# A change to a kernel

A Trainium2 kernel in raw Bass. Each change is traced through the code before it is run; then its result is given, and at the end why.

## The inputs

From the reference program:

~~~python
kernel_name = 'mk_adaln_d1_jaxref_r4_1663d6'
~~~

The reference program's inputs, by name, type and shape:

~~~text
L0_attn_hidden_states: float32 [2, 2048, 512]
L0_attn_in_proj_w: float32 [2048, 512]
L0_attn_conv_w: float32 [1024, 1, 4]
L0_attn_conv_b: float32 [1024]
L0_attn_x_proj_w: float32 [160, 1024]
L0_attn_dt_proj_w: float32 [1024, 128]
L0_attn_dt_proj_b: float32 [1024]
L0_attn_A_log: float32 [1024, 16]
L0_attn_D: float32 [1024]
L0_attn_out_proj_w: float32 [512, 1024]
L0_ffn_factors: float32 [8, 512, 512]
L0_ffn_bias: float32 [512]
L0_c: float32 [2, 512]
L0_wmod: float32 [512, 3072]
~~~

## The kernel

This version passes the check below. Parts that the changes do not touch are left out, as marked.

~~~python
# ... lines 1 to 4 stand in the diff
F32 = mybir.dt.float32
ALU = mybir.AluOpType
ACT = mybir.ActivationFunctionType
P = 128
BATCH, SEQ, DIM = 2, 2048, 512
E, N, TAPS, RANK_DT = 1024, 16, 4, 128
RANK = 8
EPS = 1e-5
ROWS = 256
LB = ROWS // P
CHUNKS = BATCH * SEQ // ROWS
KD = DIM // P
KE = E // P
PAIRS = KE // 2
UNITS = N * PAIRS
STEPS = UNITS // 2
BANKS = 3
QUAD = 4
QUADS = UNITS // QUAD
UB_RING = 3
D_RING = 4
P_RING = 8
U_PAIRS = 3
# ... lines 28 to 36 stand in the diff
STAGED = [0, 1, 2, 5, 3, 4]
MODS = 6
A_JOBS, A_FREES, C_JOBS = (6, 6), 4, 7
NORMS = 2 + LB
def wait(eng, sem, value):
    if value > 0:
        eng.wait_ge(sem, value)
def parts(unit):
    return unit // N, unit % N
def quad_of(unit):
# ... lines 47 to 77 stand in the diff
    x_rows = x.rearrange("b (n t p) d -> b n p t d", t=LB, p=P)
    out_rows = out.rearrange("b (n t p) d -> b n p t d", t=LB, p=P)
    xp_v = xp_t.rearrange("(k p) r -> p k r", p=P)
# ... lines 81 to 87 stand in the diff
            return ctx.enter_context(nc.sbuf_tensor(name, shape, F32))
        def bank(name):
            return ctx.enter_context(nc.psum_tensor(name, [P, 512], F32))
        def sem(name):
            return ctx.enter_context(nc.semaphore(name))
        win_h = [sb(f"win_h{i}", [P, KD, P]) for i in range(H_TILES)]
        win_z = [sb(f"win_z{i}", [P, KD, P]) for i in range(Z_TILES)]
        xp = sb("xp", [P, KE, RANK_DT + 2 * N])
        dtw = sb("dtw", [P, E])
        wo = sb("wo", [P, KE, DIM])
        ffn = sb("ffn", [P, KD, DIM])
        ga = sb("ga", [P, BATCH, DIM])
        gb = sb("gb", [P, BATCH, DIM])
        ident = sb("ident", [P, P])
# ... lines 102 to 104 left out
        mods = sb("mods", [P, 4, KD, BATCH])
# ... lines 106 to 108 left out
        small = sb("small", [P, 2, LB])
        ones_row = sb("ones_row", [1, P])
        bias_row = sb("bias_row", [1, DIM])
        xa = sb("xa", [P, LB, DIM])
        hT = [sb(f"hT{i}", [P, KD, ROWS]) for i in range(2)]
# ... lines 114 to 117 left out
        tanh_s = sb("tanh_s", [P, 512])
# ... lines 119 to 129 left out
        state_p = sb("state_p", [P, P_RING, 2, ROWS])
        sc_d = sb("sc_d", [P, D_RING, 2, ROWS])
        skipped = sb("skipped", [P, 2, 2, ROWS])
        carry = [sb(f"carry{i}", [P, N, KE]) for i in range(BATCH)]
        seam = [sb(f"seam{i}", [P, N, PAIRS]) for i in range(2)]
        y_rows = sb("y_rows", [P, LB, E])
        xc = sb("xc", [P, LB, DIM])
        yg = sb("yg", [P, KE, ROWS])
        z2 = pre_z[:, 0:LB * DIM].rearrange("p (t d) -> p t d", t=LB)
        h2T = xa[:, :, :].rearrange("p t d -> p (t d)").rearrange("p (k r) -> p k r", k=KD)
        stat_c = sb("stat_c", [P, LB, 6])
        mv_c = sb("mv_c", [P, LB, 2])
        nrm_c = sb("nrm_c", [P, 2, LB])
# ... lines 143 to 147 left out
        bank_a = [bank(f"bank_a{i}") for i in range(2)]
        bank_c = [bank(f"bank_c{i}") for i in range(2)]
        ub_made, decay_made, scanned = sem("ub_made"), sem("decay_made"), sem("scanned")
        turned_d, turned_p = sem("turned_d"), sem("turned_p")
        multiplied, pooled, carried = sem("multiplied"), sem("pooled"), sem("carried")
        skip_turned, y_copied = sem("skip_turned"), sem("y_copied")
        ub_product, seam_decay, seam_made, seam_zeroed = sem("ub_product"), sem("seam_decay"), sem("seam_made"), sem("seam_zeroed")
        a_full = [sem(f"a_full{i}") for i in range(2)]
        a_free = [sem(f"a_free{i}") for i in range(2)]
        c_full = [sem(f"c_full{i}") for i in range(2)]
        c_free = [sem(f"c_free{i}") for i in range(2)]
        xa_loaded, bn_a, stats_a, norm_a, z_a = sem("xa_loaded"), sem("bn_a"), sem("stats_a"), sem("norm_a"), sem("z_a")
        pre_made, tap_done, tanh_h_made, skip_made = sem("pre_made"), sem("tap_done"), sem("tanh_h_made"), sem("skip_made")
        pair_read = sem("pair_read")
        dt_made, u_made = sem("dt_made"), sem("u_made")
        h_loaded = [sem(f"h_loaded{i}") for i in range(H_TILES)]
        z_loaded = [sem(f"z_loaded{i}") for i in range(Z_TILES)]
        h_used, z_used = sem("h_used"), sem("z_used")
        bc_stored, h_copied = sem("bc_stored"), sem("h_copied")
        b_loaded = [sem(f"b_loaded{i}") for i in range(2)]
        c_loaded = [sem(f"c_loaded{i}") for i in range(2)]
        fac_added = sem("fac_added")
        xc_loaded, bn_c, stats_c, norm_c, z_c = sem("xc_loaded"), sem("bn_c"), sem("stats_c"), sem("norm_c"), sem("z_c")
        tanh_g_made, o_scaled, f_scaled, out_stored = sem("tanh_g_made"), sem("o_scaled"), sem("f_scaled"), sem("out_stored")
        small_loaded, xp_loaded, late_loaded = sem("small_loaded"), sem("xp_loaded"), sem("late_loaded")
        stage_loaded = [sem(f"stage_loaded{i}") for i in range(2)]
# ... lines 174 to 180 stand in the diff
                one_round(c, c % 2, (c + 1) // 2 if c + 1 < CHUNKS else None, (c - 1) // 2 if c else None)
        @block.sync
        def _(sp):
            def load_stage(j):
                if j >= 2:
                    sp.wait_ge(stage_used[j % 2], j // 2)
                sp.dma_start(staged[j % 2], wmod_v[STAGED[j]]).then_inc(stage_loaded[j % 2], 16)
            def store_bc(c, par):
                sp.wait_ge(a_free[1], A_FREES * c + 4)
                sp.dma_start(bc_dram[par].rearrange("i (n r) -> (i n) r", n=N), bc_s[:, :]).then_inc(bc_stored, 16)
            def load_b(c, par, h):
                if c:
                    sp.wait_ge(ub_made, QUADS * c - 2 * (1 - h))
                sp.wait_ge(bc_stored, 16 * c + 16)
                n0 = h * N // 2
                src = bc_dram[par, 0:1, n0 * ROWS:(n0 + N // 2) * ROWS].to_broadcast([P, N * ROWS // 2])
                sp.dma_start(b_all[:, n0:n0 + N // 2, :].rearrange("p n r -> p (n r)"), src).then_inc(b_loaded[h], 16)
            def load_c(c, par, h):
# ... lines 199 to 203 left out
                src = bc_dram[par, 1:2, n0 * ROWS:(n0 + N // 2) * ROWS].to_broadcast([P, N * ROWS // 2])
                sp.dma_start(c_all[:, n0:n0 + N // 2, :].rearrange("p n r -> p (n r)"), src).then_inc(c_loaded[h], 16)
            def load_h(c, m):
# ... lines 207 to 209 left out
                if i >= H_TILES:
                    (c0, m0) = divmod(i - H_TILES, KE)
                    if m0 % 2:
                        sp.wait_ge(a_full[m0 // 2 % 2], A_JOBS[m0 // 2 % 2] * c0 + 2 + m0 // 4)
                    else:
                        sp.wait_ge(h_used, PAIRS * c0 + m0 // 2 + 1)
                sp.dma_start(win_h[i % H_TILES][:, :, :], win_m[m]).then_inc(h_loaded[i % H_TILES], 16)
            def load_z(c, m):
# ... lines 218 to 224 stand in the diff
                sp.dma_start(win_z[i % Z_TILES][:, :, :], win_m[KE + m]).then_inc(z_loaded[i % Z_TILES], 16)
            sp.dma_start(ch[:, :, :], chan).then_inc(small_loaded, 16)
            sp.dma_start(cond[:, :, :], cond_t).then_inc(small_loaded, 16)
            sp.dma_start(xa[:, :, :], x_rows[0, 0]).then_inc(xa_loaded, 16)
            load_stage(0)
# ... lines 230 to 232 left out
            sp.dma_start(xp[:, :, :], xp_v).then_inc(xp_loaded, 16)
            sp.dma_start(dtw[:, :], dt_t).then_inc(xp_loaded, 16)
# ... lines 235 to 253 left out
            def one_round(c, par, la, lc):
# ... lines 255 to 281 left out
                    load_c(c + 1, 1 - par, 0)
                for m in (5, 6):
                    load_z(c, m)
            def store_out(c, par, lc):
                for t in range(LB):
# ... lines 287 to 299 stand in the diff
            pool.memset(ident[:, :], 1.0).then_inc(ident_set, 1)
            pool.wait_ge(ident_set, 1)
            pool.affine_select(out=ident[:, :], in_=ident[:, :], compare_op=ALU.is_equal, fill=0.0, base=0,
                               pattern=[[-1, P]], channel_multiplier=1).then_inc(consts_made, 1)
            for i, value in enumerate((-0.5, EPS)):
                last = pool.memset(small[:, i, :], value)
# ... lines 306 to 310 left out
            pool.memset(ones_row[:, :], 1.0).then_inc(consts_made, 1)
            pool.wait_ge(ident_set, 2)
            def deviations(c, mv, nrm, done, normed, used):
                pool.wait_ge(done, c + 1)
                wait(pool, used, c)
                pool.tensor_tensor(nrm[:, 0, :], mv[:, :, 1], small[:, 1, :], ALU.add).then_inc(normed, 1)
                pool.wait_ge(normed, NORMS * c + 1)
                pool.tensor_tensor(nrm[:, 0, :], nrm[:, 0, :], small[:, 0, :], ALU.pow).then_inc(normed, 1)
            def norm_before(c):
                deviations(c, mv_a, nrm_a, stats_a, norm_a, z_a)
            def norm_after(c):
                deviations(c, mv_c, nrm_c, stats_c, norm_c, z_c)
            def make_u(c, q):
                pair, k = PAIRS * c + q, slice(2 * q, 2 * q + 2)
                pool.wait_ge(dt_made, pair + 1)
# ... lines 326 to 332 stand in the diff
                c, g = quad // QUADS, quad % QUADS
                q, n, slot = QUAD * g // N, QUAD * g % N, quad % UB_RING
                if n == 0:
                    pool.wait_ge(u_made, PAIRS * c + q + 1)
                if q == 0 and n % (N // 2) == 0:
                    pool.wait_ge(b_loaded[2 * n // N], 16 * c + 16)
                wait(pool, scanned, QUAD * (quad - UB_RING + 1))
                pool.tensor_tensor(ub[:, slot, :, :, :],
                                   u[:, (PAIRS * c + q) % U_PAIRS, :, :].unsqueeze(1).to_broadcast([P, QUAD, 2, ROWS]),
                                   b_all[:, n:n + QUAD, :].unsqueeze(2).to_broadcast([P, QUAD, 2, ROWS]),
                                   ALU.mult).then_inc(ub_product, 1)
# ... lines 344 to 347 left out
                first = ub[:, slot, :, 1, 0]
                pool.tensor_tensor(first, first, seam[c % 2][:, n:n + QUAD, q], ALU.add).then_inc(ub_made, 1)
            def multiply_c(quad):
                c, g = quad // QUADS, quad % QUADS
                n = QUAD * g % N
                if g < N // QUAD:
# ... lines 354 to 360 stand in the diff
            def add_factor(r):
                pool.wait_ge(late_loaded, 48)
                wait(pool, fac_added, 16 * (r - 1))
                pool.dma_start(ffn[:, :, :], fac_v[r], accum_op=ALU.add).then_inc(fac_added, 16)
            norm_before(0)
# ... lines 366 to 368 left out
            def one_round(c, par, la, lc):
                for g in range(QUADS):
# ... lines 371 to 375 left out
                    if quad + UB_RING - 1 < QUADS * CHUNKS:
                        make_ub(quad + UB_RING - 1)
                    multiply_c(quad)
                    if g in (0, 2, 3):
                        make_u(c, max(g, 1))
                    if c == 0 and 3 <= g < 3 + RANK - 1:
                        add_factor(g - 2)
# ... lines 383 to 395 stand in the diff
                    dst = kept[:, n, 2 * q:2 * q + 2]
                else:
# ... lines 398 to 404 stand in the diff
                pair, n = parts(unit)
                bk = decay[bank_of[unit]]
                if n == 0:
                    act.wait_ge(dt_made, pair + 1)
                if unit >= BANKS:
                    before = freed_as[unit - BANKS]
                    keep_carry(before)
                    if on_dve(before):
                        act.activation(bk[:, ROWS:ROWS + 1], ident[:, 0:1], ACT.Copy, scale=0.0)
                        act.wait_ge(carried, carries_after(before))
# ... lines 415 to 419 left out
            def normalize(c, nrm, src, dst, chain, done):
                act.wait_ge(chain, NORMS * c + NORMS)
                for t in range(LB):
                    last = act.activation(dst[:, t, :], src[:, t, :], ACT.Identity,
                                          bias=nrm[:, 1, t:t + 1], scale=nrm[:, 0, t:t + 1])
                last.then_inc(done, 1)
            def modulate(src, dst, j, b, shift, scale):
                for i in range(2):
                    k = 2 * j + i
                    last = act.activation(dst[:, k, :], src[:, i * ROWS:(i + 1) * ROWS], ACT.Identity,
                                          bias=mods[:, shift, k, b:b + 1], scale=mods[:, scale, k, b:b + 1])
# ... lines 431 to 438 left out
            def copy_h(c, par, q):
                i, bk = q % 2, bank_a[q % 2]
                h = bk[:, :].rearrange("p (j r) -> p j r", j=2)
                pair = slice(2 * q, 2 * q + 2)
# ... lines 443 to 453 left out
                for j in range(2):
                    e = 2 * q + j
                    last = act.activation(h[:, j, :], h[:, j, :], ACT.Identity,
                                          bias=conv[:, e, TAPS:TAPS + 1], scale=conv[:, e, TAPS - 1:TAPS])
# ... lines 458 to 465 left out
            def skip(c, q):
                pair = PAIRS * c + q
# ... lines 468 to 489 left out
            def soft_dt(c, q):
                pair = PAIRS * c + q
                act.wait_ge(a_full[q % 2], A_JOBS[q % 2] * c + 5 + q // 2)
                wait(act, u_made, pair - DT_PAIRS + 1)
                wait(act, decay_made, N * (pair - DT_PAIRS + 1))
                for j in range(2):
                    e, src = 2 * q + j, bank_a[q % 2][:, j * ROWS:(j + 1) * ROWS]
                    last = act.activation(dt[:, pair % DT_PAIRS, j, :], src, ACT.Softplus, bias=ch[:, e, DT_B:DT_B + 1])
                last.then_inc(dt_made, 1)
            def seam_decays(c, par):
                act.wait_ge(dt_made, PAIRS * c + PAIRS)
                wait(act, ub_made, QUADS * (c - 1))
                for q in range(PAIRS):
                    e, slot = 2 * q + 1, (PAIRS * c + q) % DT_PAIRS
                    last = act.activation(seam[par][:, :, q], decay_rate[:, e, :], ACT.Exp, scale=dt[:, slot, 1, 0:1])
                last.then_inc(seam_decay, 1)
# ... lines 506 to 518 stand in the diff
                normalize(c, nrm_c, xc, z2, norm_c, z_c)
            def modulate_after(c, par, j):
                act.wait_ge(c_full[j], C_JOBS * c + 6)
                if j == 0 and c < CHUNKS - 2:
                    act.wait_ge(a_full[0], A_JOBS[0] * (c + 2) + 1)
                    act.wait_ge(a_full[1], A_JOBS[1] * (c + 2) + 1)
                modulate(bank_c[j], h2T, j, par, SB, CB).then_inc(c_free[j], 1)
            def rows_absolute(i):
                act.wait_ge(stage_used[i], 2)
                wait(act, rows_made, BATCH * i)
# ... lines 529 to 553 left out
            def one_round(c, par, la, lc):
                for s in range(STEPS):
                    step = STEPS * c + s
                    pair = 2 * step // N
# ... lines 558 to 591 left out
                            seam_decays(c + 1, 1 - par)
                    if lc is not None:
                        if s in (1, 3, 5):
                            tanh_gate(c - 1, {1: 1, 3: 2, 5: 3}[s])
                        if s == 20:
                            z_after(c - 1)
# ... lines 598 to 615 stand in the diff
                pe.wait_ge(skip_made, pair + 1)
                wait(pe, y_copied, pair)
                for j in range(2):
                    for t in range(LB):
                        at = (2 * t + j) * P
                        last = pe.matmul(y_bank[:, at:at + P], skipped[:, pair % 2, j, t * P:(t + 1) * P], ident[:, :],
                                         start=(j == 0 and t == 0), stop=False, is_transpose=True, skip_group_check=True)
                last.then_inc(skip_turned, 1)
            def turn_state(tile, last_of_pair):
                for j in range(2):
                    for t in range(LB):
                        at = (2 * t + j) * P
                        last = pe.matmul(y_bank[:, at:at + P], tile[:, j, t * P:(t + 1) * P], ident[:, :],
                                         start=False, stop=last_of_pair, is_transpose=True, skip_group_check=True)
                return last
            def turn_on_dve(unit):
                if on_dve(unit):
                    i = products_after(unit)
                    pe.wait_ge(multiplied, i)
# ... lines 635 to 641 stand in the diff
            def turn_states(step):
                quad = step // 2
                first = quad % (N // QUAD) == 0
                if step % 2 and quad:
                    turn_on_pool(quad - 1)
                if step % 2 and first:
                    turn_skip(quad // (N // QUAD))
# ... lines 649 to 663 left out
            def project_in(dst, tile, hTc, j):
                for k in range(KD):
                    last = pe.matmul(dst[:, j * ROWS:(j + 1) * ROWS], tile[:, k, :], hTc[:, k, :],
                                     start=(k == 0), stop=(k == KD - 1))
                return last
# ... lines 669 to 702 left out
            def project_gate(c, par, q, j):
                if j == 0:
                    wait(pe, c_free[q % 2], C_JOBS * c + q // 2)
                i = KE * c + 2 * q + j
                pe.wait_ge(z_loaded[i % Z_TILES], 16 * (i // Z_TILES + 1))
                last = project_in(bank_c[q % 2], win_z[i % Z_TILES], hT[par], j)
                last.then_inc(c_full[q % 2] if j else z_used, 1)
            def turn_sums(c, q):
                pe.wait_ge(y_copied, PAIRS * c + q + 1)
                pe.wait_ge(c_free[q % 2], C_JOBS * c + 2 + q // 2)
                for j in range(2):
                    for t in range(LB):
                        m = 2 * q + j
                        last = pe.transpose(bank_c[q % 2][:, j * ROWS + t * P:j * ROWS + (t + 1) * P],
                                            y_rows[:, t, m * P:(m + 1) * P], ident[:, :])
                last.then_inc(c_full[q % 2], 1)
            def project_out(c, t, q):
                if q == 0:
                    pe.wait_ge(c_free[t], C_JOBS * c + 4)
                pe.wait_ge(c_free[q % 2], C_JOBS * c + 3 + q // 2)
                for k in (2 * q, 2 * q + 1):
                    last = pe.matmul(bank_c[t][:, :], yg[:, k, t * P:(t + 1) * P], wo[:, k, :],
                                     start=(k == 0), stop=(k == KE - 1))
                if t == LB - 1 and q < PAIRS - 1:
                    last.then_inc(pair_read, 1)
                if q == PAIRS - 1:
                    last.then_inc(c_full[t], 1)
            def turn_z(c, j):
                pe.wait_ge(z_c, c + 1)
                pe.wait_ge(c_free[j], C_JOBS * c + 5)
                for i in range(2):
                    for t in range(LB):
                        k = 2 * j + i
                        last = pe.transpose(bank_c[j][:, i * ROWS + t * P:i * ROWS + (t + 1) * P],
                                            z2[:, t, k * P:(k + 1) * P], ident[:, :])
                last.then_inc(c_full[j], 1)
            def ffn_bias(c, t):
                pe.wait_ge(c_free[0], C_JOBS * c + 6)
                pe.wait_ge(c_free[1], C_JOBS * c + 6)
                pe.matmul(bank_c[t][:, :], ones_row[:, :], bias_row[:, :], start=True, stop=False)
            def project_ffn(c, t, ks):
                for k in ks:
                    last = pe.matmul(bank_c[t][:, :], h2T[:, k, t * P:(t + 1) * P], ffn[:, k, :],
# ... lines 746 to 751 stand in the diff
                    pe.wait_ge(mods_made, j // 4 * 2 + 1)
                if j == 4:
                    pe.wait_ge(rows_made, 2 * BATCH)
                for m in range(KD):
                    for k in range(KD):
                        last = pe.matmul(bank_c[0][:, m * BATCH:(m + 1) * BATCH], staged[j % 2][:, k, m * P:(m + 1) * P],
                                         cond_h[:, k, :], start=(k == 0), stop=(k == KD - 1))
# ... lines 759 to 786 left out
            def one_round(c, par, la, lc):
                for s in range(STEPS):
# ... lines 789 to 822 left out
                    if lc is not None:
# ... lines 824 to 841 left out
                        if s == 23:
                            project_ffn(c - 1, 0, (3,))
                        if s == 24:
                            ffn_bias(c - 1, 1)
                            project_ffn(c - 1, 1, (0,))
                        if s == 25:
# ... lines 848 to 874 stand in the diff
                quad, i = quad_of(unit)
                pair, n = parts(unit)
                q, carried_in = pair % PAIRS, carry[pair // PAIRS % 2]
                bk = decay[bank_of[unit]]
                dve.wait_ge(decay_made, unit + 1)
                if i == 0:
                    dve.wait_ge(ub_made, quad + 1)
# ... lines 882 to 890 stand in the diff
            def multiply_c(unit):
                if not on_dve(unit):
                    return
                n, i, bk = unit % N, products_after(unit) - 1, decay[bank_of[unit]]
                if unit % UNITS < N:
                    dve.wait_ge(c_loaded[2 * n // N], 16 * (unit // UNITS) + 16)
                wait(dve, turned_d, i - D_RING + 1)
                dve.wait_ge(scanned, unit + 1)
                dve.tensor_tensor(sc_d[:, i % D_RING, :, :], bk[:, :].rearrange("p (j r) -> p j r", j=2),
                                  c_all[:, n:n + 1, :].to_broadcast([P, 2, ROWS]), ALU.mult).then_inc(multiplied, 1)
            def stats(c, src, stat, bn, used):
                wait(dve, used, c)
# ... lines 903 to 905 left out
            def means(c, stat, mv, bn, done, normed):
                dve.wait_ge(bn, c + 1)
                wait(dve, normed, NORMS * c)
                for t in range(LB):
                    last = dve.bn_aggr(mv[:, t, :], stat[:, t, :])
                last.then_inc(done, 1)
            def shifts(c, mv, nrm, normed):
                dve.wait_ge(normed, NORMS * c + 2)
                for t in range(LB):
                    dve.tensor_scalar(nrm[:, 1, t:t + 1], mv[:, t, 0:1], nrm[:, 0, t:t + 1], -1.0,
                                      ALU.mult, ALU.mult).then_inc(normed, 1)
# ... lines 917 to 919 left out
            def taps(c, q):
                bk = bank_a[q % 2]
                dve.wait_ge(pre_made, PAIRS * c + q + 1)
                for k in range(TAPS - 1):
                    for j in range(2):
                        e, part = 2 * q + j, bk[:, j * ROWS:(j + 1) * ROWS]
                        if k:
                            dve.wait_ge(tap_done, 6 * (4 * c + q) + 2 * (k - 1) + j + 1)
                        dve.scalar_tensor_tensor(out=part, in0=pre[q % 2][:, j, k:k + ROWS], scalar=conv[:, e, k:k + 1],
                                                 in1=part, op0=ALU.mult, op1=ALU.add).then_inc(tap_done, 1)
            def silu_before(c, q):
                dve.wait_ge(tanh_h_made, PAIRS * c + q + 1)
                wait(dve, skip_made, PAIRS * (c - 1) + q + 1)
                wait(dve, u_made, PAIRS * (c - 1) + q + 1)
                dve.scalar_tensor_tensor(out=hc[:, 2 * q:2 * q + 2, :].rearrange("p k r -> p (k r)"), in0=tanh_s[:, :],
                                         scalar=1.0, in1=bank_a[q % 2][:, :], op0=ALU.add,
                                         op1=ALU.mult).then_inc(a_free[q % 2], 1)
            def silu_gate(c, q):
                if q == 0 and c:
                    dve.wait_ge(c_full[1], C_JOBS * (c - 1) + 5)
                dve.wait_ge(tanh_g_made, PAIRS * c + q + 1)
# ... lines 941 to 946 stand in the diff
                dve.tensor_tensor(part, bank_c[q % 2][:, :], part, ALU.mult).then_inc(c_free[q % 2], 1)
            def residual_mixer(c, par, t):
                if t == 0:
                    dve.wait_ge(xc_loaded, 16 * c + 16)
                dve.wait_ge(c_full[t], C_JOBS * c + 5)
                dve.tensor_tensor(bank_c[t][:, :], bank_c[t][:, :], ga[:, par, :], ALU.mult).then_inc(o_scaled, 1)
                dve.wait_ge(o_scaled, LB * c + t + 1)
                dve.tensor_tensor(xc[:, t, :], bank_c[t][:, :], xc[:, t, :], ALU.add).then_inc(c_free[t], 1)
            def stats_after(c):
                dve.wait_ge(c_free[0], C_JOBS * c + 5)
                dve.wait_ge(c_free[1], C_JOBS * c + 5)
                stats(c, xc, stat_c, bn_c, stats_c)
            def scale_ffn(c, par, t):
                dve.wait_ge(c_full[t], C_JOBS * c + 7)
                dve.tensor_tensor(bank_c[t][:, :], bank_c[t][:, :], gb[:, par, :], ALU.mult).then_inc(f_scaled, 1)
                dve.wait_ge(f_scaled, LB * c + t + 1)
                dve.tensor_tensor(xc[:, t, :], bank_c[t][:, :], xc[:, t, :], ALU.add).then_inc(c_free[t], 1)
            def copy_mods(j, kind):
                dve.wait_ge(stage_used[j % 2], j // 2 + 1)
                dst = mods[:, kind, :, :].rearrange("p k b -> p (k b)")
# ... lines 967 to 1004 left out
            def one_round(c, par, la, lc):
                for s in range(STEPS):
# ... lines 1007 to 1032 left out
                    if lc is not None:
# ... lines 1034 to 1043 left out
                        if s in (26, 27):
                            scale_ffn(c - 1, 1 - par, s - 26)
                    if la is not None:
                        if s == 31 and c + 2 < CHUNKS:
                            stats_before(c + 2)
                        if s in (10, 12, 15, 17):
# ... lines 1050 to 1070 stand in the diff
    from concourse.bass_utils import run_bass_kernel_spmd
    def tiles(a):
        a = np.asarray(a)
        return a.reshape(a.shape[0] // P, P, -1).transpose(1, 0, 2)
    at = {k.removeprefix("L0_"): np.asarray(v) for k, v in inputs.items()}
# ... lines 1076 to 1088 left out
~~~

## The check

Each version is built for the chip and then run in the instruction-level simulator with its race detector on. The run must end, and the outputs must be finite and agree with the reference within bounds. A version can fail by a data race, a semaphore race, a deadlock, NaN or inf, wrong values, a read of memory that it has not written, or a refusal by the build. The simulator fills memory that was never written with NaN and refuses most reads of bytes that still belong to an earlier tile.

## Change 1, to the kernel above

~~~diff
--- before.py
+++ after.py
@@ -1,4 +1,5 @@
 from contextlib import ExitStack
+import itertools
 import math
 import concourse.bass as bass
 from concourse import mybir
@@ -28,9 +29,11 @@
 H_TILES, Z_TILES = 3, 3
 DT_PAIRS = 5
 ON_POOL = (2, 2, 2, 2, 3, 2, 3, 3, 3, 2, 2, 1, 2, 1, 1, 1)
+FIRST_POOL = (2, 1, 1, 1, 1, 1, 2, 2, 2, 2, 2, 1, 2, 1, 1, 1)
+LAST_POOL = (2, 2, 2, 2, 1, 2, 1, 2, 1, 2, 1, 2, 1, 2, 1, 1)
+POOLED = FIRST_POOL + ON_POOL * (CHUNKS - 2) + LAST_POOL
 EARLY = (46, 54)
-PRODUCTS = UNITS - sum(ON_POOL)
-CARRIES = PRODUCTS + QUADS
+FINAL = CHUNKS - 1
 CONV_B, DT_B, SKIP, A_AT = TAPS, TAPS + 1, TAPS + 2, TAPS + 3
 CHAN = A_AT + N
 SA, CA, SB, CB = range(4)
@@ -47,31 +50,40 @@
     return unit // QUAD, unit % QUAD
 def on_dve(unit):
     quad, i = quad_of(unit)
-    return i < QUAD - ON_POOL[quad % QUADS]
+    return i < QUAD - POOLED[quad]
+def freed_at(unit):
+    if not on_dve(unit):
+        return unit
+    return unit + (0.6 if unit % UNITS in EARLY else 1.5)
+def count(flags):
+    return list(itertools.accumulate(int(flag) for flag in flags))
+ALL_UNITS = range(UNITS * CHUNKS)
+DVE_COUNT = count(on_dve(u) for u in ALL_UNITS)
+FREED = sorted(ALL_UNITS, key=freed_at)
+CARRIED_COUNT = dict(zip(FREED, count(on_dve(u) or u % QUAD == QUAD - 1 for u in FREED)))
 def products_after(unit):
-    c, left = unit // UNITS, unit % UNITS + 1
-    return PRODUCTS * c + sum(on_dve(u) for u in range(left))
+    return DVE_COUNT[unit]
 def carries_after(unit):
-    c, u = unit // UNITS, unit % UNITS
-    order = sorted(range(UNITS), key=freed_at)
-    return CARRIES * c + sum(on_dve(v) or v % QUAD == QUAD - 1 for v in order[:order.index(u) + 1])
-def freed_at(u):
-    return u + (0 if not on_dve(u) else 0.6 if u in EARLY else 1.5)
-def freed(i):
-    c, i = i // UNITS, i % UNITS
-    return UNITS * c + sorted(range(UNITS), key=freed_at)[i]
+    return CARRIED_COUNT[unit]
 def bank_table():
-    order = [freed(i) for i in range(UNITS * CHUNKS)]
     banks = []
-    for unit in range(UNITS * CHUNKS):
-        banks.append(unit if unit < BANKS else banks[order[unit - BANKS]])
-    return banks, order
-def first_slot(quad):
-    return sum(ON_POOL[:quad % QUADS]) % P_RING
+    for unit in ALL_UNITS:
+        banks.append(unit if unit < BANKS else banks[FREED[unit - BANKS]])
+    return banks
+def slot_table():
+    slots, slot = [], 0
+    for k in POOLED:
+        if slot + k > P_RING:
+            slot = 0
+        slots.append(slot)
+        slot += k
+    return slots
+FIRST_SLOT = slot_table()
+def slots_of(quad):
+    return range(FIRST_SLOT[quad], FIRST_SLOT[quad] + POOLED[quad])
 def turned_before(quad):
-    slots = set(range(first_slot(quad), first_slot(quad) + ON_POOL[quad % QUADS]))
     before = quad - 1
-    while before >= 0 and slots.isdisjoint(range(first_slot(before), first_slot(before) + ON_POOL[before % QUADS])):
+    while before >= 0 and set(slots_of(quad)).isdisjoint(slots_of(before)):
         before -= 1
     return before + 1
 def build(nc, x, win_m, xp_t, dt_t, wo_t, chan, cond_t, wmod, factors, bias, out):
@@ -81,7 +93,7 @@
     wo_v = wo_t.rearrange("(k p) d -> p k d", p=P)
     wmod_v = wmod.rearrange("(k p) (j d) -> j p k d", p=P, j=MODS)
     fac_v = factors.rearrange("r (k p) d -> r p k d", p=P)
-    bank_of, freed_as = bank_table()
+    bank_of, freed_as = bank_table(), FREED
     bc_dram = nc.dram_tensor("bc_scratch", (2, 2, N * ROWS), F32).ap()
     with ExitStack() as ctx:
         def sb(name, shape):
@@ -174,7 +186,10 @@
         stage_used = [sem(f"stage_used{i}") for i in range(2)]
         consts_made, rate_exp, cond_tanh, prep = sem("consts_made"), sem("rate_exp"), sem("cond_tanh"), sem("prep")
         bias_scaled = sem("bias_scaled")
+        sums_out, norm_l, shift_l, z_l, h2_made = sem("sums_out"), sem("norm_l"), sem("shift_l"), sem("z_l"), sem("h2_made")
         mods_made, rows_abs, rows_sign, rows_made, ident_set = sem("mods_made"), sem("rows_abs"), sem("rows_sign"), sem("rows_made"), sem("ident_set")
+        last_par = FINAL % 2
+        a_jobs, a_frees, c_jobs = A_JOBS[0] * CHUNKS, A_FREES * CHUNKS, C_JOBS * (CHUNKS - 1)
         block = ctx.enter_context(nc.Block())
         def rounds(one_round):
             for c in range(CHUNKS):
@@ -218,7 +233,9 @@
                 i = KE * c + m
                 if i >= Z_TILES:
                     (c0, m0) = divmod(i - Z_TILES, KE)
-                    if m0 % 2:
+                    if m0 % 2 and c0 == FINAL:
+                        sp.wait_ge(a_full[m0 // 2 % 2], a_jobs + 1 + m0 // 4)
+                    elif m0 % 2:
                         sp.wait_ge(c_full[m0 // 2 % 2], C_JOBS * c0 + 1 + m0 // 4)
                     else:
                         sp.wait_ge(z_used, PAIRS * c0 + m0 // 2 + 1)
@@ -287,13 +304,14 @@
                     sp.wait_ge(c_free[t], C_JOBS * (c + 1))
                 sp.dma_start(out_rows[par, lc], xc[:, :, :]).then_inc(out_stored, 16)
             rounds(one_round)
-            last = CHUNKS - 1
-            load_z(last, 7)
-            store_out(last - 1, 0, CHUNKS // 2 - 1)
-            sp.wait_ge(out_stored, 16 * last)
+            load_z(FINAL, 7)
+            store_out(FINAL - 1, 0, CHUNKS // 2 - 1)
+            sp.wait_ge(out_stored, 16 * FINAL)
             sp.dma_start(xc[:, :, :], x_rows[1, CHUNKS // 2 - 1]).then_inc(xc_loaded, 16)
-            store_out(last, 1, CHUNKS // 2 - 1)
-            sp.wait_ge(out_stored, 16 * CHUNKS)
+            for t in range(LB):
+                sp.wait_ge(c_free[t], c_jobs + 2)
+                sp.dma_start(out_rows[1, CHUNKS // 2 - 1, :, t, :], xc[:, t, :]).then_inc(out_stored, 16)
+            sp.wait_ge(out_stored, 16 * (CHUNKS + 1))
             sp.wait_ge(bc_stored, 16 * CHUNKS)
         @block.gpsimd
         def _(pool):
@@ -326,7 +344,8 @@
                 pool.tensor_tensor(u[:, pair % U_PAIRS, :, :], dt[:, pair % DT_PAIRS, :, :], hc[:, k, :], ALU.mult).then_inc(u_made, 1)
             def make_seam(c, par):
                 pool.wait_ge(seam_decay, c + 1)
-                wait(pool, carried, CARRIES * (c - 1))
+                if c >= 2:
+                    pool.wait_ge(carried, carries_after(UNITS * (c - 1) - 1))
                 odd = carry[par][:, :, :].rearrange("p n (q j) -> p n q j", j=2)[:, :, :, 1]
                 pool.tensor_tensor(seam[par][:, :, :], seam[par][:, :, :], odd, ALU.mult).then_inc(seam_made, 1)
             def make_ub(quad):
@@ -354,7 +373,7 @@
                     pool.wait_ge(c_loaded[2 * n // N], 16 * c + 16)
                 pool.wait_ge(scanned, QUAD * (quad + 1))
                 pool.wait_ge(carried, carries_after(QUAD * quad + QUAD - 1))
-                k, slot = ON_POOL[g], first_slot(quad)
+                k, slot = POOLED[quad], FIRST_SLOT[quad]
                 part = state_p[:, slot:slot + k, :, :]
                 pool.tensor_tensor(part, part, c_all[:, n + QUAD - k:n + QUAD, :].unsqueeze(2).to_broadcast([P, k, 2, ROWS]),
                                    ALU.mult).then_inc(pooled, 1)
@@ -383,13 +402,19 @@
                     if la is not None and g == 12:
                         make_u(c + 1, 0)
             rounds(one_round)
-            norm_after(CHUNKS - 1)
+            for t in range(LB):
+                pool.wait_ge(stats_c, FINAL + 1 + t)
+                if t == 0:
+                    pool.wait_ge(z_c, FINAL)
+                pool.tensor_tensor(nrm_c[:, 0, t:t + 1], mv_c[:, t, 1:2], small[:, 1, 0:1], ALU.add).then_inc(norm_l, 1)
+                pool.wait_ge(norm_l, 2 * t + 1)
+                pool.tensor_tensor(nrm_c[:, 0, t:t + 1], nrm_c[:, 0, t:t + 1], small[:, 0, 0:1], ALU.pow).then_inc(norm_l, 1)
         @block.scalar
         def _(act):
             def keep_carry(unit):
                 quad, i = quad_of(unit)
                 pair, n = parts(unit)
-                q, kept, k = pair % PAIRS, carry[pair // PAIRS % 2], ON_POOL[quad % QUADS]
+                q, kept, k = pair % PAIRS, carry[pair // PAIRS % 2], POOLED[quad]
                 if on_dve(unit):
                     act.wait_ge(multiplied, products_after(unit))
                     src = decay[bank_of[unit]][:, :].rearrange("p (j r) -> p j r", j=2)[:, :, ROWS - 1]
@@ -398,7 +423,7 @@
                     act.wait_ge(scanned, unit + 1)
                     if i < QUAD - 1:
                         return
-                    src = state_p[:, first_slot(quad):first_slot(quad) + k, :, ROWS - 1]
+                    src = state_p[:, FIRST_SLOT[quad]:FIRST_SLOT[quad] + k, :, ROWS - 1]
                     dst = kept[:, n + 1 - k:n + 1, 2 * q:2 * q + 2]
                 act.activation(dst, src, ACT.Copy).then_inc(carried, 1)
             def decays(unit):
@@ -506,13 +531,21 @@
             def tanh_gate(c, q):
                 act.wait_ge(c_full[q % 2], C_JOBS * c + q // 2 + 1)
                 if q == 0:
-                    prepared = min(c + 1, CHUNKS - 1)
-                    act.wait_ge(bc_stored, 16 * (prepared + 1))
-                    act.wait_ge(a_full[0], A_JOBS[0] * (prepared + 1))
-                    act.wait_ge(a_full[1], A_JOBS[1] * (prepared + 1))
+                    act.wait_ge(bc_stored, 16 * (c + 2))
+                    act.wait_ge(a_full[0], A_JOBS[0] * (c + 2))
+                    act.wait_ge(a_full[1], A_JOBS[1] * (c + 2))
                 if q:
                     act.wait_ge(c_free[(q - 1) % 2], C_JOBS * c + (q - 1) // 2 + 1)
                 act.activation(tanh_s[:, :], bank_c[q % 2][:, :], ACT.Tanh, scale=0.5).then_inc(tanh_g_made, 1)
+            def tanh_gate_last(q):
+                act.wait_ge(a_full[q % 2], a_jobs + q // 2 + 1)
+                if q == 0:
+                    act.wait_ge(bc_stored, 16 * CHUNKS)
+                    act.wait_ge(a_full[1], a_jobs)
+                    act.wait_ge(c_free[1], C_JOBS * (FINAL - 1) + 2)
+                else:
+                    act.wait_ge(a_free[(q - 1) % 2], a_frees + (q - 1) // 2 + 1)
+                act.activation(tanh_s[:, :], bank_a[q % 2][:, :], ACT.Tanh, scale=0.5).then_inc(tanh_g_made, 1)
             def z_after(c):
                 if c + 2 < CHUNKS:
                     act.wait_ge(tap_done, 6 * PAIRS * (c + 3))
@@ -598,18 +631,27 @@
                         if s == 21:
                             act.wait_ge(mods_made, 4)
                             modulate_after(c - 1, 1 - par, 0)
-                    if s == 29:
+                    if la is not None and s == 29:
                         tanh_gate(c, 0)
+                    if la is None and s in (20, 21, 23, 25):
+                        tanh_gate_last({20: 0, 21: 1, 23: 2, 25: 3}[s])
             rounds(one_round)
-            last = CHUNKS - 1
             for i in range(UNITS * CHUNKS - BANKS, UNITS * CHUNKS):
                 keep_carry(freed_as[i])
             copy_y(PAIRS * CHUNKS - 1)
-            for q in range(1, PAIRS):
-                tanh_gate(last, q)
-            z_after(last)
-            modulate_after(last, 1, 0)
-            modulate_after(last, 1, 1)
+            for t in range(LB):
+                act.wait_ge(shift_l, t + 1)
+                act.activation(z2[:, t, :], xc[:, t, :], ACT.Identity,
+                               bias=nrm_c[:, 1, t:t + 1], scale=nrm_c[:, 0, t:t + 1]).then_inc(z_l, 1)
+            for t in range(LB):
+                for j in range(2):
+                    act.wait_ge(a_full[j], a_jobs + 5 + t)
+                    for i in range(2):
+                        k = 2 * j + i
+                        made = act.activation(h2T[:, k, t * P:(t + 1) * P], bank_a[j][:, i * ROWS + t * P:i * ROWS + (t + 1) * P],
+                                              ACT.Identity, bias=mods[:, SB, k, last_par:last_par + 1],
+                                              scale=mods[:, CB, k, last_par:last_par + 1])
+                made.then_inc(h2_made, 1)
         @block.tensor
         def _(pe):
             def turn_skip(pair):
@@ -635,7 +677,7 @@
                     turn_state(sc_d[:, (i - 1) % D_RING, :, :], False).then_inc(turned_d, 1)
             def turn_on_pool(quad):
                 pe.wait_ge(pooled, quad + 1)
-                k, slot = ON_POOL[quad % QUADS], first_slot(quad)
+                k, slot = POOLED[quad], FIRST_SLOT[quad]
                 for i in range(k):
                     last = turn_state(state_p[:, slot + i, :, :], i == k - 1 and quad % (N // QUAD) == N // QUAD - 1)
                 last.then_inc(turned_p, 1)
@@ -746,6 +788,42 @@
                                      start=False, stop=(k == KD - 1))
                 if k == KD - 1:
                     last.then_inc(c_full[t], 1)
+            def project_gate_last(q, j):
+                if j == 0 and q < 2:
+                    pe.wait_ge(a_free[q], a_frees)
+                    pe.wait_ge(dt_made, PAIRS * CHUNKS)
+                elif j == 0:
+                    pe.wait_ge(a_free[q % 2], a_frees + 1)
+                i = KE * FINAL + 2 * q + j
+                pe.wait_ge(z_loaded[i % Z_TILES], 16 * (i // Z_TILES + 1))
+                made = project_in(bank_a[q % 2], win_z[i % Z_TILES], hT[last_par], j)
+                made.then_inc(a_full[q % 2] if j else z_used, 1)
+            def turn_sums_last(q):
+                pe.wait_ge(y_copied, PAIRS * FINAL + q + 1)
+                pe.wait_ge(a_free[q % 2], a_frees + 2 + q // 2)
+                for j in range(2):
+                    for t in range(LB):
+                        m = 2 * q + j
+                        made = pe.transpose(bank_a[q % 2][:, j * ROWS + t * P:j * ROWS + (t + 1) * P],
+                                            y_rows[:, t, m * P:(m + 1) * P], ident[:, :])
+                made.then_inc(a_full[q % 2], 1)
+            def project_out_last(t, q):
+                if q == 0:
+                    pe.wait_ge(c_free[t], c_jobs)
+                pe.wait_ge(a_free[q % 2], a_frees + 3 + q // 2)
+                for k in (2 * q, 2 * q + 1):
+                    made = pe.matmul(bank_c[t][:, :], yg[:, k, t * P:(t + 1) * P], wo[:, k, :],
+                                     start=(k == 0), stop=(k == KE - 1))
+                made.then_inc(c_full[t] if q == PAIRS - 1 else sums_out, 1)
+            def turn_z_last(t):
+                pe.wait_ge(z_l, t + 1)
+                for j in range(2):
+                    pe.wait_ge(a_free[j], a_frees + 4)
+                    for i in range(2):
+                        k = 2 * j + i
+                        made = pe.transpose(bank_a[j][:, i * ROWS + t * P:i * ROWS + (t + 1) * P],
+                                            z2[:, t, k * P:(k + 1) * P], ident[:, :])
+                    made.then_inc(a_full[j], 1)
             def mod_columns(j):
                 pe.wait_ge(stage_loaded[j % 2], 16 * (j // 2 + 1))
                 if j in (1, 5):
@@ -848,27 +926,43 @@
                             project_ffn(c - 1, 1, (1,))
                         if s == 26:
                             project_ffn(c - 1, 1, (2, 3))
-                    if s in (26, 27, 28, 30):
-                        project_gate(c, par, s // 28, {26: 0, 27: 1, 28: 0, 30: 1}[s])
-                    if s == 31:
-                        project_gate(c, par, 2, 0)
-                        if la is None:
-                            project_gate(c, par, 2, 1)
+                    if la is not None:
+                        if s in (26, 27, 28, 30):
+                            project_gate(c, par, s // 28, {26: 0, 27: 1, 28: 0, 30: 1}[s])
+                        if s == 31:
+                            project_gate(c, par, 2, 0)
+                    else:
+                        if s in (17, 18, 20, 22):
+                            q = {17: 0, 18: 1, 20: 2, 22: 3}[s]
+                            project_gate_last(q, 0)
+                            project_gate_last(q, 1)
+                        if s in (25, 26, 28):
+                            turn_sums_last({25: 0, 26: 1, 28: 2}[s])
+                        if s == 28:
+                            project_out_last(0, 0)
+                        if s == 29:
+                            project_out_last(1, 0)
+                            project_out_last(0, 1)
+                        if s == 30:
+                            project_out_last(1, 1)
+                            project_out_last(0, 2)
+                        if s == 31:
+                            project_out_last(1, 2)
             rounds(one_round)
-            last = CHUNKS - 1
             turn_on_pool(QUADS * CHUNKS - 1)
-            project_gate(last, 1, 3, 0)
-            project_gate(last, 1, 3, 1)
-            for q in range(PAIRS):
-                turn_sums(last, q)
+            turn_sums_last(3)
+            project_out_last(0, 3)
+            project_out_last(1, 3)
             for t in range(LB):
-                for q in range(PAIRS):
-                    project_out(last, t, q)
-            turn_z(last, 0)
-            turn_z(last, 1)
+                turn_z_last(t)
             for t in range(LB):
-                ffn_bias(last, t)
-                project_ffn(last, t, range(KD))
+                pe.wait_ge(c_free[t], c_jobs + 1)
+                pe.matmul(bank_c[t][:, :], ones_row[:, :], bias_row[:, :], start=True, stop=False)
+                pe.wait_ge(h2_made, t + 1)
+                for k in range(KD):
+                    made = pe.matmul(bank_c[t][:, :], h2T[:, k, t * P:(t + 1) * P], ffn[:, k, :],
+                                     start=False, stop=(k == KD - 1))
+                made.then_inc(c_full[t], 1)
         @block.vector
         def _(dve):
             def scan(unit):
@@ -882,9 +976,9 @@
                 if on_dve(unit):
                     dst = bk[:, :]
                 else:
-                    if i == QUAD - ON_POOL[quad % QUADS]:
+                    if i == QUAD - POOLED[quad]:
                         wait(dve, turned_p, turned_before(quad))
-                    dst = state_p[:, first_slot(quad) + i - QUAD + ON_POOL[quad % QUADS], :, :].rearrange("p j r -> p (j r)")
+                    dst = state_p[:, FIRST_SLOT[quad] + i - QUAD + POOLED[quad], :, :].rearrange("p j r -> p (j r)")
                 dve.tensor_tensor_scan(dst, bk[:, :],
                                        ub[:, quad % UB_RING, i, :, :].rearrange("p j r -> p (j r)"),
                                        carried_in[:, n, 2 * q:2 * q + 1], ALU.mult, ALU.add).then_inc(scanned, 1)
@@ -941,6 +1035,17 @@
                 dve.scalar_tensor_tensor(out=yg[:, 2 * q:2 * q + 2, :].rearrange("p k r -> p (k r)"), in0=tanh_s[:, :],
                                          scalar=1.0, in1=bank_c[q % 2][:, :], op0=ALU.add,
                                          op1=ALU.mult).then_inc(c_free[q % 2], 1)
+            def silu_gate_last(q):
+                if q == 0:
+                    dve.wait_ge(c_full[1], C_JOBS * (FINAL - 1) + 5)
+                dve.wait_ge(tanh_g_made, PAIRS * FINAL + q + 1)
+                dve.scalar_tensor_tensor(out=yg[:, 2 * q:2 * q + 2, :].rearrange("p k r -> p (k r)"), in0=tanh_s[:, :],
+                                         scalar=1.0, in1=bank_a[q % 2][:, :], op0=ALU.add,
+                                         op1=ALU.mult).then_inc(a_free[q % 2], 1)
+            def gate_sums_last(q):
+                dve.wait_ge(a_full[q % 2], a_jobs + 3 + q // 2)
+                part = yg[:, 2 * q:2 * q + 2, :].rearrange("p k r -> p (k r)")
+                dve.tensor_tensor(part, bank_a[q % 2][:, :], part, ALU.mult).then_inc(a_free[q % 2], 1)
             def gate_sums(c, q):
                 dve.wait_ge(c_full[q % 2], C_JOBS * c + 3 + q // 2)
                 part = yg[:, 2 * q:2 * q + 2, :].rearrange("p k r -> p (k r)")
@@ -1050,21 +1155,39 @@
                             silu_before(c + 1, {10: 0, 12: 1, 15: 2, 17: 3}[s])
                         if s in (8, 10, 13, 15):
                             taps(c + 1, {8: 0, 10: 1, 13: 2, 15: 3}[s])
-                    if s == 30:
+                    if la is not None and s == 30:
                         silu_gate(c, 0)
+                    if la is None:
+                        if s in (20, 21, 23, 25):
+                            silu_gate_last({20: 0, 21: 1, 23: 2, 25: 3}[s])
+                        if s in (26, 27, 29):
+                            gate_sums_last({26: 0, 27: 1, 29: 2}[s])
             rounds(one_round)
-            last = CHUNKS - 1
-            for q in range(1, PAIRS):
-                silu_gate(last, q)
-            for q in range(PAIRS):
-                gate_sums(last, q)
-            residual_mixer(last, 1, 0)
-            residual_mixer(last, 1, 1)
-            stats_after(last)
-            means(last, stat_c, mv_c, bn_c, stats_c, norm_c)
-            shifts(last, mv_c, nrm_c, norm_c)
-            scale_ffn(last, 1, 0)
-            scale_ffn(last, 1, 1)
+            gate_sums_last(3)
+            for t in range(LB):
+                dve.wait_ge(c_full[t], c_jobs + 1)
+                if t == 0:
+                    dve.wait_ge(xc_loaded, 16 * CHUNKS)
+                dve.tensor_tensor(bank_c[t][:, :], bank_c[t][:, :], ga[:, last_par, :], ALU.mult).then_inc(o_scaled, 1)
+                dve.wait_ge(o_scaled, LB * FINAL + t + 1)
+                dve.tensor_tensor(xc[:, t, :], bank_c[t][:, :], xc[:, t, :], ALU.add).then_inc(c_free[t], 1)
+                dve.wait_ge(c_free[t], c_jobs + 1)
+                if t == 0:
+                    dve.wait_ge(stats_c, FINAL)
+                dve.bn_stats(stat_c[:, t, :], xc[:, t, :]).then_inc(bn_c, 1)
+                dve.wait_ge(bn_c, FINAL + 1 + t)
+                if t == 0:
+                    dve.wait_ge(norm_c, NORMS * FINAL)
+                dve.bn_aggr(mv_c[:, t, :], stat_c[:, t, :]).then_inc(stats_c, 1)
+            for t in range(LB):
+                dve.wait_ge(norm_l, 2 * t + 2)
+                dve.tensor_scalar(nrm_c[:, 1, t:t + 1], mv_c[:, t, 0:1], nrm_c[:, 0, t:t + 1], -1.0,
+                                  ALU.mult, ALU.mult).then_inc(shift_l, 1)
+            for t in range(LB):
+                dve.wait_ge(c_full[t], c_jobs + 2)
+                dve.tensor_tensor(bank_c[t][:, :], bank_c[t][:, :], gb[:, last_par, :], ALU.mult).then_inc(f_scaled, 1)
+                dve.wait_ge(f_scaled, LB * FINAL + t + 1)
+                dve.tensor_tensor(xc[:, t, :], bank_c[t][:, :], xc[:, t, :], ALU.add).then_inc(c_free[t], 1)
 def kernel(**inputs):
     import numpy as np
     import concourse.bacc as bacc
~~~

### Trace

1. Hunks in order.
 - The header adds `FIRST_POOL`, `LAST_POOL`, a 256-entry `POOLED` and `FINAL`, and drops `PRODUCTS` and `CARRIES`.
 - The helpers become global tables: `DVE_COUNT`, `FREED`, `CARRIED_COUNT`, `FIRST_SLOT` (the `state_p` slots).
 - New semaphores: `sums_out`, `norm_l`, `shift_l`, `z_l`, `h2_made`. New constants: `last_par`, `a_jobs`, `a_frees`, `c_jobs`.
 - SP: the `load_z` wait for the last chunk, the tail, and two half stores of `xc`.
 - Pool: the `make_seam` wait, slots, and the last norm per row block.
 - ACT: slots, `tanh_gate_last`, and a per-t tail writing `z2` and `h2T` from `bank_a`.
 - PE: `project_gate_last`, `turn_sums_last` and `turn_z_last` on `bank_a`; `project_out_last` on `bank_c`; a new FFN tail.
 - DVE: slots, `silu_gate_last`, `gate_sums_last`, and a per-t tail.

2. Constants: CHUNKS = 2*2048/256 = 16, FINAL = 15, UNITS = 64, QUADS = 16. `POOLED` has 16 + 16*14 + 16 = 256 entries, one per quad. `a_jobs` = 96, `a_frees` = 64, `c_jobs` = 105, and `last_par` = 1.

3. Slots. The first quads use k = 2,1,1,1,1,1, which gives slots 0,2,3,4,5,6. Quad 6 has k = 2; slot 7 + 2 > 8, so it takes 0. `turned_before(6)` walks back to quad 0, the nearest overlap, and returns 1. The DVE waits `turned_p` >= 1 before its first scan into that slot. `pooled` itself waited for `carried`, so the ACT read of the slot is also over. The ring closes.

4. Does the global sort mix chunks? Unit 63 is always pooled (key 63), and unit 62 is on the DVE (key 63.5), below 64. Chunk order holds. In `make_seam`, however, `carries_after(UNITS * (c - 1) - 1)` is the count at unit 63, and the carry of unit 62 comes after it. The old `CARRIES * (c - 1)` included that carry, so the wait is one short for `carry[par]` at n = 14, q = 3. The other wait, `pool.wait_ge(seam_decay, c + 1)`, is raised by ACT after `dt_made` covers chunk c. ACT emits the last `soft_dt` of c only after `decay_made` reaches three pairs of chunk c-1. The carry of unit 62 in chunk c-2 belongs to the bank freed for about the third or fourth unit of chunk c-1, so it lies far earlier on ACT. The Trainium skill's ScalarE queue is strict FIFO, and the carry is thus behind the `seam_decay` increment.

5. `bank_a` reuse in the last round. `project_gate_last(0)` at s = 17 waits `a_free[0]` >= 64 and `dt_made` >= 64; bank 1 waits `a_free[1]` >= 64. Those cover `silu_before`, the B/C copies and `soft_dt`. q = 2 waits 65, raised by `silu_gate_last(0)`. Sums wait 66 (q = 0, 1) and 67 (q = 2, 3); the gates on each bank raise 65 and 66, and the sums 67 and 68. `a_full` runs 97, 98 for gates, 99, 100 for sums and 101, 102 for `turn_z_last`. The counts agree with `a_jobs + 3 + q // 2` and `a_jobs + 5 + t`.

6. `tanh_s`. `tanh_gate_last(0)` waits `c_free[1]` >= 7*14 + 2 = 100, which is the silu of q = 3 in chunk 14, and `bc_stored`, which stands on `a_free[1]` >= 64. Later q wait `a_free[(q - 1) % 2]`. Every previous reader is finished.

7. Can the moved gates lock up? PE at s = 20 waits for the DVE silu of q = 0, that for the ACT tanh at s = 20, and that for PE at s = 17. PE at s = 22 waits for silu q = 1, from ACT s = 21. `z_after(14)` on ACT precedes the tanh and needs earlier norm work. SP's load of tile 5 waits `z_used` >= 62, tile 6 waits `a_full[1]` >= 97, and tile 7 waits `z_used` >= 63, each raised by an earlier gate job. No cycle appears; SP's earlier order in the round is left out.

8. Output projection. `project_out_last(t, 0)` waits `c_free[t]` >= 105, raised by `scale_ffn(14, t)` at s = 26, 27. It needs `a_free` 67 from `gate_sums_last(0)` on the DVE at s = 26, whose transposes PE issued at s = 25. The two groups use separate banks.

9. Statistics tail. `stats_c` goes 15 → 16 → 17, `bn_c` likewise, and Pool waits 16 and 17. `norm_l` waits 1 and 3, then the DVE waits 2 and 4. `nrm_c` is guarded by `z_c` >= 15 and `mv_c` by `norm_c` >= 60. The x load into `xc` waits for `out_stored` 240. Final stores add 32, total 272 = 16*17. Counts meet.

10. The tail transposes. ACT issues both `z2` activations, raising `z_l` to 1 and then 2, and only then reads `bank_a` for t = 0. PE's `turn_z_last(0)` waits `z_l` >= 1 and `a_free[j]` >= 68, then writes columns 0–127 and 256–383 of both banks. `turn_z_last(1)` waits `z_l` >= 2 and again `a_free[j]` >= 68, already met, and writes columns 128–255 and 384–511 of the same two banks.

11. Does anything hold those second writes back until ACT has read t = 0? ACT's reads come after `act.wait_ge(a_full[j], a_jobs + 5 + t)`, i.e. 101, which the t = 0 transposes raise. The reads raise only `h2_made`. PE first waits on `h2_made` in the FFN loop, after both `turn_z_last` calls. `z_l` = 2 is raised before the t = 0 reads on ACT, so it does not cover them. PE's writes of t = 1 and ACT's reads of t = 0 are therefore unordered.

12. Are disjoint columns enough? The columns share one 2 KiB bank and all four quadrants. The Trainium skill's PSUM page says a TensorE write and a ScalarE read of one bank × quadrant at once collide even on disjoint columns, and that the guard must be by bank. The overlap is also likely in time: the event that releases PE's t = 1 transposes into `bank_a[0]`, the end of the second `z2` activation, is the one after which ACT begins reading `bank_a[0]`. The removed form waited for a full bank: `turn_z` wrote all four blocks before `c_full`, and `modulate_after` read after that.

13. Remaining tail: h2T columns are written by ACT before `h2_made` 1 and 2, and PE reads them after; the bias matmul waits `c_free[t]` >= 106, behind `residual`; `xc` is rewritten after `c_full[t]` 107, behind `h2_made` and so behind the `z2` reads. These hold.

14. Weighing: slots, carries and counts hold as far as printed. The one open place is `turn_z_last(1)` against the ACT reads of t = 0 in `bank_a[0]` and `bank_a[1]`, which no semaphore orders. Values would probably agree if bank sharing were not policed, which is the main chance of a pass. The forecast is a data race of the PSUM bank kind, in the tail of the last chunk.

Verdict before the run: it fails with a data race (chance of passing: 25 in 100).

### Result

The version failed with a data race.

~~~text
PsumBankConflict: PSUM bank conflict (core 0): PE WRITE(bank_a0) and the earlier Activation READ(bank_a0) both use PSUM bank 4, partitions 0-31, and nothing orders them: the earlier instruction is Activation instruction #4418 and engine PE is only synchronized with Activation instructions through #4416.
Prior Instruction I-10665 : ACT Activation out=[dt.float32@xa_set+256:[[1024, 128], [1, 128]]] in=[dt.float32@bank_a0_set+256:[[512, 128], [1, 128]], dt.float32@mods_set+19:[[32, 128], [1, 1]], dt.float32@mods_set+27:[[32, 128], [1, 1]], 0] func=ActivationFunctionType.Identity 
Current Instruction I-19416 :  PE Matmult wait:S[a_free0]>=68 out=[dt.float32@bank_a0_set+128:[[512, 128], [1, 128]]] in=[dt.float32@ident_set:[[128, 128], [1, 128]], dt.float32@pre_z_set+512:[[1036, 128], [1, 128]]] start_tensor_calc=True stop_tensor_calc=True is_transpose=True tile_size=(128, 128) tile_position=(0, 0) 
~~~

## Trying a fix

Steps 11 and 12 found this fault. The PE write to `bank_a0` +128 is `turn_z_last(1)`, i = 0; Activation #4418, reading `bank_a0` +256, is t = 0, i = 1. PE's `z_l` wait likely covers only #4416, the second `z2` write. `h2_made` must guard both banks.

~~~diff
--- before.py
+++ after.py
@@ -818,4 +818,5 @@
             def turn_z_last(t):
                 pe.wait_ge(z_l, t + 1)
+                wait(pe, h2_made, t)
                 for j in range(2):
                     pe.wait_ge(a_free[j], a_frees + 4)
~~~

`h2_made` reaches 1 with the last t = 0 read of `bank_a1`, after those of `bank_a0` in ACT order, so the t = 1 transposes wait for both banks. The count can be met: those reads need only `a_full[j]` >= 101 from `turn_z_last(0)`, and both `z2` writes precede them. No memory or semaphore is added. What remains is a hidden fault in the FFN tail, whose printed counts 106 and 107 agree. Chance of passing: 90 in 100.

The patched version passed the check.

The pass confirms that waiting for `h2_made` >= 1 before the t = 1 transposes orders the named pair and lets the tail finish; the patched version was not run on a chip. It cures the fault. It orders a little more than the rule asks: the t = 1 transposes into `bank_a0` also wait for the t = 0 reads of `bank_a1`. "`h2_made` must guard both banks" is too strong: another semaphore raised after each bank's reads could serve.

## Why change 1 failed

The deciding rule is from the Trainium skill's PSUM page: two engines may not use one bank × quadrant at once, even at disjoint columns. The check asks for an order between them. Before the change `turn_z` filled a bank in one go and `modulate_after` read it only after `c_full[j]`, so no later piece followed. A run on the chip would go wrong whenever the two accesses overlap: the page reports an error status, and colliding readers mostly get wrong data.

The trace in hindsight. The forecast was right. Steps 10 to 12 decided it and hold. The last clause of step 4 turns the order round: ACT runs the carry of unit 62 first and raises `seam_decay` after it, which is why the wait on `seam_decay` covers that carry. The recount agrees on slots 0,2,3,4,5,6 then 0 for quad 6, on `a_full` 97 to 102, and on 272 = 16*17.

Steps 5 and 7 rest partly on left-out lines, namely the B/C copies and SP's order. The patched version keeps the slot tables, the `make_seam` wait and the moved gates, so its pass settles those doubts for the simulator. What values an unpoliced overlap would give, raised in step 14, was not run.

To carry over. When a PSUM handoff between two of TensorE, ScalarE and VectorE is split into column pieces, check that the later piece's write is ordered against the earlier piece's read in the same bank and quadrant; disjoint columns do not remove the collision.
